# A change to a kernel

A Trainium2 kernel in raw Bass. Each change is traced through the code before it is run; then its result is given, and at the end why.

## The inputs

From the reference program:

~~~python
kernel_name = 'mk_decoder_postln_d1_seqx_r8_0944d7'
~~~

The reference program's inputs, by name, type and shape:

~~~text
x: float32 [4, 256, 256]
ctx_1024: float32 [4, 256, 128]
L0_attn_wq: float32 [256, 256]
L0_attn_bq: float32 [256]
L0_attn_wk: float32 [256, 256]
L0_attn_bk: float32 [256]
L0_attn_wv: float32 [256, 256]
L0_attn_bv: float32 [256]
L0_attn_wg: float32 [256, 256]
L0_attn_bg: float32 [256]
L0_attn_wo: float32 [256, 256]
L0_attn_bo: float32 [256]
L0_attn_gn_w: float32 [256]
L0_attn_gn_b: float32 [256]
L0_attn_gamma: float32 [16]
L0_xattn_in_proj_w: float32 [256, 128]
L0_xattn_conv_w: float32 [256, 4]
L0_xattn_conv_b: float32 [256]
L0_xattn_x_proj_w: float32 [40, 256]
L0_xattn_dt_proj_w: float32 [256, 8]
L0_xattn_dt_proj_b: float32 [256]
L0_xattn_A_log: float32 [256, 16]
L0_xattn_D: float32 [256]
L0_ffn_Wg: float32 [8, 256]
L0_ffn_W1: float32 [896, 256]
L0_ffn_W2: float32 [256, 896]
L0_ffn_W3: float32 [896, 256]
L0_ffn_A1: float32 [8, 32, 256]
L0_ffn_B1: float32 [8, 896, 32]
L0_ffn_A2: float32 [8, 32, 896]
L0_ffn_B2: float32 [8, 256, 32]
L0_ffn_A3: float32 [8, 32, 256]
L0_ffn_B3: float32 [8, 896, 32]
~~~

## The kernel

This version passes the check below. Parts that the changes do not touch are left out, as marked.

~~~python
import concourse.bass as bass
from concourse import mybir
from contextlib import ExitStack
B, S, H = 4, 256, 256
P = 128
NT, NH2 = S // P, H // P
HEADS, DH = 16, 16
GH = P // DH
DI, DS, DR, DC = 256, 16, 8, 4
E, R, F = 8, 32, 896
FM = F // P
EPS = 1e-5
# ... lines 13 to 21 left out
for _n, _w in (("bq", 2), ("bk", 2), ("bg", 2), ("gnw", 2), ("gnb", 2), ("cw", 2 * DC), ("cb", 2),
# ... lines 23 to 37 left out
PER = dict(
# ... lines 39 to 43 left out
    kv_ready=1, sc_ready=8, av_done=4, gn_step=12, gn_pow=1, ro_lin=2, ro_ready=1, xb_ready=1,
# ... lines 45 to 47 left out
    xl_ready=1, am_ready=4, amh_ready=4, aml_ready=4,
# ... lines 49 to 58 left out
GEN_END = [("sc_ready", i + 1) for i in range(8)] + [("gn_step", 6), ("gn_step", 9), ("r1_ready", 1), ("zT_ready", 1)]
# ... lines 60 to 96 left out
def decoder_layer(nc, x, xT, ctxT, vec, rows, gamma, wattn, wssm, wdt, wroute, wff, wsp, out):
# ... lines 98 to 102 left out
    with ExitStack() as ctx:
# ... lines 104 to 127 left out
        def v_(name):
            a, b_ = VEC[name]
            return vec_sb[:, a:b_]
# ... lines 131 to 183 left out
        gavg = sb("gavg", P, 2, 2)
        gsq = sb("gsq", P, 2)
        gvar = sb("gvar", P, 2)
        grs = sb("grs", P, 2)
        gscale = sb("gscale", P, 2)
        gms = sb("gms", P, 2)
        gshift = sb("gshift", P, 2)
# ... lines 191 to 260 left out
        sem = {n: ctx.enter_context(nc.semaphore(n)) for n in PER}
# ... lines 262 to 280 left out
        def need(eng, name, b, n):
            value = (GEN_BASE[b] if name == "gen_filled" else b * PER[name]) + n
            if value > 0:
                eng.wait_ge(sem[name], value + (name in GIVEN))
# ... lines 285 to 416 left out
            spread(B - 1)
            store(B - 1)
            need(sp, "y_out", B, 0)
        @block.gpsimd
        def _(pool):
            pc = sem["pool_const"]
            pool.memset(ident[:], 0.0).then_inc(pc, 1)
            pool.memset(xpad[:], 0.0).then_inc(pc, 1)
            pool.wait_ge(pc, 1)
            pool.affine_select(out=ident[:], in_=ident[:], compare_op=ALU.not_equal, fill=1.0, base=0,
                               pattern=[[-1, P]], channel_multiplier=1).then_inc(pc, 1)
            pool.memset(headblk[:], 1.0).then_inc(pc, 1)
            pool.memset(mhalf[:], -0.5).then_inc(pc, 1)
            pool.memset(decay[:], 0.0).then_inc(pc, 1)
            pool.wait_ge(pc, 4)
            blk = headblk[:].rearrange("p (g r) -> p g r", r=DH)
            pool.affine_select(out=blk, in_=blk, compare_op=ALU.is_ge, fill=0.0, base=0,
                               pattern=[[-DH, GH], [0, DH]], channel_multiplier=1).then_inc(pc, 1)
            pool.memset(spread_raw, 0.0).then_inc(pc, 1)
            pool.wait_ge(pc, 8)
            pool.affine_select(out=blk, in_=blk, compare_op=ALU.is_ge, fill=0.0, base=DH - 1,
                               pattern=[[DH, GH], [0, DH]], channel_multiplier=-1).then_inc(pc, 1)
            pool.memset(vpad[:], 0.0).then_inc(pc, 1)
            pool.memset(geps[:], 0.0).then_inc(pc, 1)
            for e_ in range(E):
                pool.memset(slots8[:, e_:e_ + 1], float(E - e_)).then_inc(pc, 1)
            for i in range(6):
                view = spread_raw[:, min(i, 4) * P:(min(i, 4) + 1) * P].rearrange("q (e r) -> q e r", r=R)
                step, base = (-1, -(E * (i // 2) + 4 * (i % 2))) if i < 4 else (0, -(2 * E + i - 4))
                if i == 5:
                    pool.wait_ge(pc, 16 + E)
                pool.affine_select(out=view, in_=view, compare_op=ALU.not_equal, fill=1.0, base=base,
                                   pattern=[[step, 4], [0, R]], channel_multiplier=1).then_inc(pc, 1)
            pool.wait_ge(pc, 17 + E)
            pool.tensor_scalar_mul(headavg[:], headblk[:], 1.0 / DH).then_inc(pc, 1)
            def drive_unit(b, i):
                j, c = i % 2, i // 2
                if i == 0:
                    need(pool, "du_ready", b, 1)
                if j == 0:
                    need(pool, f"b_in{c % 2}", b - 1, 16 * (c // 2 + 1))
                if i >= RING:
                    need(pool, "y_part", b, i - RING + 2)
                pool.tensor_tensor(ring[:, i % RING], du[:, j].unsqueeze(1).broadcast_to([P, UN, S]),
                                   brow[:, c % 2], ALU.mult).then_inc(sem["drive_ready"], 1)
            def times_c(b, i):
                j, c = i % 2, i // 2
                need(pool, f"c_in{c % 2}", b - 1, 16 * (c // 2 + 1))
                need(pool, "state_ready", b, i + 1)
                need(pool, "out_ready", b, i)
                unit = ring[:, i % RING]
                pool.tensor_tensor(unit, unit, crow[:, c % 2], ALU.mult).then_inc(sem["out_ready"], 1)
            def split_high(c):
                if c == 0:
                    pool.wait_ge(sem["w_raw0"], 16)
                pool.tensor_copy(wflat[:, 0, 0, c * BLOCK:(c + 1) * BLOCK], raw_block(0, c)).then_inc(sem["pool_high"], 1)
            def split_low(w, c):
                cs = slice(c * BLOCK, (c + 1) * BLOCK)
                name, at = HIGH_SEM[w]
                pool.wait_ge(sem[name], at + c + 1)
                pool.tensor_tensor(wflat[:, 1, w, cs], raw_block(w, c), wflat[:, 0, w, cs], ALU.subtract
                                   ).then_inc(sem["w_low"], 1)
            def decayed_queries(b):
                need(pool, "q_ready", b, 2)
                if b == 0:
                    pool.wait_ge(sem["mask_ready"], MASKS)
                pool.tensor_tensor(qd[:], q_sb[:, :, P:], qdec[:], ALU.mult).then_inc(sem["qd_ready"], 1)
            def bias(b):
                need(pool, "xn_in", b, 16)
                if b == 0:
                    pool.wait_ge(sem["w_rows"], 16)
                pool.tensor_tensor(xb[:], xn_sb[:], bo_row.unsqueeze(1).broadcast_to([P, NT, H]), ALU.add
                                   ).then_inc(sem["xb_ready"], 1)
            def root(b, src, dst, ready, n, done):
                need(pool, ready, b, n)
                pool.tensor_tensor(dst[:], src[:], mhalf[:], ALU.pow).then_inc(sem[done], 1)
            def first_times_c(b, i):
                j, c = i % 2, i // 2
                if c in (0, 2):
                    pool.wait_ge(sem[f"c_first{c // 2}"], 16)
# ... lines 497 to 502 stand in the diff
                pool.tensor_tensor(ro[:], rlin[:], gate[:], ALU.mult).then_inc(sem["ro_ready"], 1)
            def first(b, nb):
                need(pool, "u_ready", b, 1)
                bias(b)
                split_high(0)
                split_high(1)
                need(pool, "dt_step", b, 4)
                split_high(2)
                split_high(3)
                decayed_queries(b)
                split_low(0, 0)
                split_low(0, 1)
                for i in range(UNITS):
# ... lines 516 to 521 stand in the diff
                        root(b, ve, rs, "r1_ready", 7, "r1_pow")
                    if i in LOW_POOL:
                        split_low(*LOW_POOL[i])
                root(b, ve, rs, "r2_ready", 9, "r2_pow")
            def stage(b, fb, nb):
# ... lines 527 to 534 stand in the diff
                    drive_unit(b, 1)
                    decayed_queries(b)
                need(pool, "am_ready", fb, 4)
                pool.tensor_tensor(mkT[:, 1], mkT[:, 0], mkT[:, 1], ALU.add).then_inc(sem["mk1_ready"], 1)
                for n, (m, k) in enumerate(MAIN):
# ... lines 540 to 545 stand in the diff
                            root(b, ve, rs, "r1_ready", 7, "r1_pow")
                        for i in SCANS[n]:
                            if i + 2 < UNITS:
                                drive_unit(b, i + 2)
                            if i in ON_POOL:
# ... lines 551 to 556 stand in the diff
                        need(pool, "q3_ready", fb, n + 1)
                        need(pool, "xs_used", fb, max(n - 3, 0))
                        need(pool, "xsum_ready", fb, MAIN[n - 4][0] + 1 if n >= 4 else 0)
                        pool.tensor_tensor(xs[:, n % 4], fq[:, m % 2], ratioT[:], ALU.mult).then_inc(sem["xs_ready"], 1)
                        early = MAIN.index((m, 0))
                        need(pool, "xs_ready", fb, m + 1)
                        if b is not None and m == 0:
                            need(pool, "gate_ready", b, 1)
                        if b is not None and m == 2:
                            need(pool, "av_done", b, 4)
                        pool.tensor_tensor(xsums[m], xs[:, early % 4], xs[:, n % 4], ALU.add
                                           ).then_inc(sem["xsum_ready"], 1)
                    if b is not None and n == 13:
                        root(b, ve, rs, "r2_ready", 9, "r2_pow")
                if b is None:
                    root(fb, ve3, rs3, "r3_ready", 8, "r3_pow")
            pool.wait_ge(pc, CONSTS)
            batches(pool, first, stage)
        @block.scalar
        def _(act):
            act.dma_start(ctx_sb[:], ctxT[0]).then_inc(sem["ctx_in"], 16)
            act.dma_start(gamma_b[:], gamma.partition_broadcast(P)).then_inc(sem["w_gamma"], 16)
            act.dma_start(wattn_sb[:, 0], wattn[:, 0:2 * H].rearrange("p (k n) -> p k n", k=2)).then_inc(sem["w_q"], 16)
            act.wait_ge(sem["w_vec"], 16)
            act.activation(nega[:], v_("alog").rearrange("p (j n) -> p j n", j=2), ACT.Exp).then_inc(sem["act_const"], 1)
            act.wait_ge(sem["dve_const"], 3)
            act.wait_ge(sem["pool_const"], PADDED)
            def decays(b, i):
                j, c = i % 2, i // 2
                if i == 0:
                    need(act, "dt_step", b, 4)
                to = decay_of(b, i)
                if b == 0 or i not in BANKED:
                    need(act, "state_ready", b, {9: 4, 12: 5, 14: 10}.get(i, max(i - 1, 0)) if b > 0 else max(i - 1, 0))
                elif i == BANKED[0]:
                    need(act, "sc_ready", b, 8)
                else:
                    need(act, "out_ready", b, max(k for k in BANKED if k < i) + 1)
                if b > 0 and i in BANKED:
                    act.activation(to[:, :, 0:1], mhalf[:].unsqueeze(2), ACT.Copy, scale=0.0)
                for n in range(UN):
                    s_ = c * UN + n
                    act.activation(to[:, n, 1:], delta[:, j, 1:], ACT.Exp, scale=nega[:, j, s_:s_ + 1]
                                   ).then_inc(sem["decay_ready"], 1)
            def bank(b, name):
                i = g_sc(b) + G_Z if name == "Z" else order(b).index(name)
                need(act, "gen_filled", b, i + 1)
                return v3(gen[gen_at(b, i)][:], S)
            def conv_input(b):
                g = bank(b, "IN")
                need(act, "drive_ready", b, 0)
                for j in range(2):
                    if j == 1:
                        act.activation(xpad[:, :, DC - 1:], g, ACT.Copy).then_inc(sem["conv_in"], 1)
                    act.activation(cv[:, j], g[:, j], ACT.Identity, bias=cbh[:, j:j + 1],
                                   scale=cwh[:, j, DC - 1:DC]).then_inc(sem["conv_in"], 1)
            def conv_tanh(b):
                need(act, "conv_step", b, 6)
                act.activation(cth, cv[:], ACT.Tanh).then_inc(sem["conv_tanh"], 1)
            def queries(b):
                g = bank(b, "Q")
                need(act, "qd_ready", b, 0)
                for t in range(2):
                    act.activation(q_sb[:, t], g[:, t], ACT.Identity, bias=v_("bq")[:, t:t + 1]).then_inc(sem["q_ready"], 1)
            def keys(b):
                if b == 0:
                    act.wait_ge(sem["head_filled"], H_K)
                    g = xf[1]
                else:
                    g = bank(b, "K")
                for t in range(2):
                    act.activation(kT[:, t], g[:, t], ACT.Identity, bias=v_("bk")[:, t:t + 1]).then_inc(sem["k_ready"], 1)
            def low_rank(b):
                g = bank(b, "DBL")
                need(act, "bc_out", b, 0)
                act.activation(dbl[:], g[0:DR + 2 * DS, 0], ACT.Copy).then_inc(sem["dbl_ready"], 1)
            def positive(b, g):
                for j in range(2):
                    act.activation(dt_pos[:, j], g[:, j], ACT.Relu, bias=v_("dtb")[:, j:j + 1]).then_inc(sem["dt_parts"], 1)
            def softplus(b):
                softplus_exp(b)
                softplus_log(b)
            def softplus_exp(b):
                g = bank(b, "DT")
                for j in range(2):
                    act.activation(dt_abs[:, j], g[:, j], ACT.Abs, bias=v_("dtb")[:, j:j + 1]).then_inc(sem["dt_parts"], 1)
                need(act, "dt_parts", b, 2)
                act.activation(dt_e, dt_abs[:], ACT.Exp, scale=-1.0).then_inc(sem["dt_exp"], 1)
            def softplus_log(b):
                need(act, "dt_exp", b, 1)
                act.activation(dt_ln[:], dt_e, ACT.Ln, bias=1.0).then_inc(sem["dt_log"], 1)
            def gate_linear(b):
# ... lines 649 to 654 left out
                for t in range(2):
                    act.activation(glin[:, t], g[:, t], ACT.Identity, bias=bgh[:, t:t + 1], scale=0.5
# ... lines 657 to 663 left out
            def start_y(b):
                for j in range(2):
                    act.activation(yT[:, j], u[:, j], ACT.Copy, scale=v_("D")[:, j:j + 1]).then_inc(sem["y_init"], 1)
# ... lines 667 to 669 left out
            def normed(b, src, dst, ready, done):
                need(act, ready, b, 1)
                for t in range(NT):
                    act.activation(dst[:, t], src[:, t], ACT.Identity, bias=nm[:, t:t + 1], scale=rs[:, t:t + 1]
                                   ).then_inc(sem[done], 1)
            def am_high(fb, which):
                for i in which:
                    need(act, "am_ready", fb, i + 1)
# ... lines 678 to 712 left out
            def spare(s):
# ... lines 714 to 717 left out
                if kind == "K":
# ... lines 719 to 721 left out
                    for t in range(2):
                        act.activation(spare_k[:, t], g[:, t], ACT.Identity, bias=v_("bk")[:, t:t + 1]
                                       ).then_inc(sem["spare_k_ready"], 1)
                else:
                    if turn:
                        act.wait_ge(sem["g_out"], 16)
                    for t in range(2):
                        act.activation(spare_g[:, t], g[:, t], ACT.Identity, bias=bgh[:, t:t + 1], scale=0.5
                                       ).then_inc(sem["spare_g_ready"], 1)
            def norm_lin(b):
                need(act, "gn_step", b, 12)
                for t in range(2):
                    act.activation(rlin[:, t], ret[:, t], ACT.Identity, bias=gshift[:, t:t + 1],
                                   scale=gscale[:, t:t + 1]).then_inc(sem["ro_lin"], 1)
# ... lines 736 to 852 left out
            def stage(b, fb, nb):
                later(b, fb)
                for n in range(len(MAIN)):
# ... lines 856 to 869 left out
                    if n == 10 and b is not None and fb > 0:
                        need(act, "r3_shift", fb - 1, 1)
                        for t in range(NT):
                            act.activation(yo[:, t], r3[:, t], ACT.Identity, bias=nm3[:, t:t + 1], scale=rs3[:, t:t + 1]
# ... lines 874 to 883 left out
        def _(pe):
# ... lines 885 to 1069 left out
            def shrink(fb, n):
# ... lines 1071 to 1075 left out
                if n == 0:
                    need(pe, "am_ready", fb, 4)
# ... lines 1078 to 1140 left out
            def group_mean(b):
                gen_free(b, g_sc(b) + G_MEAN)
                need(pe, "gn_step", b, 5)
                mm(gen[gen_at(b, g_sc(b) + G_MEAN)][:, 0:4], headavg[:], gmv[:].rearrange("p t s -> p (t s)"), start=True, stop=True
                   ).then_inc(sem["gen_filled"], 1)
            def group_var(b):
                gen_free(b, g_sc(b) + G_VAR)
                need(pe, "gn_step", b, 8)
# ... lines 1149 to 1358 left out
        def _(dve):
            dc = sem["dve_const"]
            dve.wait_ge(sem["w_vec"], 16)
            dve.tensor_scalar(bgh[:], v_("bg"), 0.5, None, ALU.mult).then_inc(dc, 1)
            dve.tensor_scalar(cwh[:].rearrange("p j k -> p (j k)"), v_("cw"), 0.5, None, ALU.mult).then_inc(dc, 1)
            dve.tensor_scalar(cbh[:], v_("cb"), 0.5, None, ALU.mult).then_inc(dc, 1)
# ... lines 1365 to 1432 left out
            def positive(b):
# ... lines 1434 to 1436 left out
                for j in range(2):
                    dve.tensor_scalar(dt_pos[:, j], g[:, j], v_("dtb")[:, j:j + 1], 0.0, ALU.add, ALU.max
                                      ).then_inc(sem["dt_parts"], 1)
            def step_small(b):
# ... lines 1441 to 1443 left out
                dve.tensor_tensor(dt_w[:], dt_e, dt_w[:], ALU.subtract).then_inc(sem["dt_step"], 1)
# ... lines 1445 to 1479 left out
                if i - 1 in ON_POOL:
                    need(dve, "out_ready", b, i)
                unit = ring[:, i % RING]
                dve.tensor_tensor(unit, decay_of(b, i) if i in BANKED else unit, crow[:, c % 2], ALU.mult
                                  ).then_inc(sem["out_ready"], 1)
            def decayed(b, i):
                need(dve, "gen_filled", b, g_sc(b) + i + 1)
                need(dve, "av_done", b, i // 2)
                dve.tensor_tensor(sc[:, i % 2].rearrange("p (c a) i -> p c a i", c=2),
                                  gen[gen_at(b, g_sc(b) + i)][:].rearrange("p (c a i) -> p c a i", c=2, a=2),
                                  dmask[:, 2 * i:2 * i + 2].unsqueeze(1).broadcast_to([P, 2, 2, P]),
                                  ALU.mult).then_inc(sem["sc_ready"], 1)
            def masked_inputs(fb, which):
                for i in which:
                    slot = AM_ORDER[i]
                    need(dve, "mk_ready", fb, max(slot % 2, i) + 1 if i < 2 else slot % 2 + 1)
                    if i == 0 and fb == 0:
                        need(dve, "gate_lin", 1, 2)
                    if i >= 2:
                        need(dve, "aml_ready", fb, i - 1)
                    dve.tensor_tensor(am_of(fb, slot)[:], a2p[slot // 2][:], mkT[:, slot % 2], ALU.mult
                                      ).then_inc(sem["am_ready"], 1)
            def low_inputs(fb, which):
                for i in which:
                    need(dve, "amh_ready", fb, i + 1)
                    slot = AM_ORDER[i]
                    dve.tensor_tensor(am[:, 1, slot], am_of(fb, slot)[:], am[:, 0, slot], ALU.subtract
                                      ).then_inc(sem["aml_ready"], 1)
            def norm_stats(b, src, st_, mv_, ve_, ready, n):
                need(dve, ready, b, n)
                for t in range(NT):
                    dve.bn_stats(st_[:, t], src[:, t]).then_inc(sem[ready], 1)
                need(dve, ready, b, n + 2)
                dve.memset(ve_[:], EPS).then_inc(sem[ready], 1)
                for t in range(NT):
                    dve.bn_aggr(mv_[:, t], st_[:, t]).then_inc(sem[ready], 1)
                need(dve, ready, b, n + 5)
                dve.tensor_tensor(ve_[:], mv_[:, :, 1], ve_[:], ALU.add).then_inc(sem[ready], 1)
            def norm_shift(b, mv_, rs_, nm_, pow_, done):
                need(dve, pow_, b, 1)
                dve.scalar_tensor_tensor(nm_[:], mv_[:, :, 0], -1.0, rs_[:], ALU.mult, ALU.mult).then_inc(sem[done], 1)
            def norm_apply(b, src, mv_, rs_, dst, pow_, done):
                need(dve, pow_, b, 1)
                for t in range(NT):
                    dve.tensor_scalar(dst[:, t], src[:, t], mv_[:, t, 0:1], rs_[:, t:t + 1], ALU.subtract, ALU.mult
                                      ).then_inc(sem[done], 1)
            def first_scan(b, i):
                flat = lambda ap: ap.rearrange("p n t -> p (n t)")
                need(dve, "decay_ready", b, UN * (i + 1))
                need(dve, "drive_ready", b, i + 1)
                if i >= RING:
                    need(dve, "y_part", b, i - RING + 2)
                dve.tensor_tensor_scan(flat(ring[:, i % RING]), flat(decay[:, i % 2]), flat(drives[i % 3][:]), 0.0,
                                       ALU.mult, ALU.add).then_inc(sem["state_ready"], 1)
            def first(b, nb):
                conv(b)
                masks(10, HEADS)
                dve.wait_ge(sem["mask_ready"], HEADS)
                dve.wait_ge(sem["w_rows"], 16)
                dve.wait_ge(sem["pool_const"], CONSTS)
                token_values(b)
                query_decays()
                token_keys(b)
                positive(b)
                step_small(b)
                step_sum(b)
                need(dve, "dt_step", b, 4)
                dve.tensor_tensor(du[:], delta[:], u[:], ALU.mult).then_inc(sem["du_ready"], 1)
                chunk_state(b)
                decayed(b, 0)
                decayed(b, 1)
                for i in range(UNITS):
                    first_scan(b, i)
                    if 1 <= i <= 3:
                        decayed(b, 2 * i)
                        decayed(b, 2 * i + 1)
                    if i == 4:
                        group_stats(b)
                        gate_silu(b)
                    if i == 5:
# ... lines 1560 to 1567 stand in the diff
                        attended(b, first_r1)
                    if i == 13:
                        norm_shift(b, mv, rs, nm, "r1_pow", "r1_shift")
                    if i in SPARE_DVE:
                        spare_values(SPARE_DVE[i])
                z_gate(b)
                need(dve, "decay_ready", b, 2 * DS)
                crossed(b)
                norm_stats(b, r2, st, mv, ve, "r2_ready", 3)
                norm_shift(b, mv, rs, nm, "r2_pow", "r2_shift")
                seam(b, nb)
            def seam(b, nb):
                if nb is not None:
                    conv(nb)
                need(dve, "x2T_ready", b, 2)
                dve.tensor_tensor(x2s[:, 1], xf[XF_BANK[X_X2]][:], x2s[:, 0], ALU.subtract).then_inc(sem["xl_ready"], 1)
                route(b, 0)
                route(b, 1)
            def end_sum(fb):
                need(dve, "down_done", fb, 2)
                need(dve, "keep_ready", fb, 1)
                for t in range(NT):
                    dve.scalar_tensor_tensor(r3[:, t], ret[:, t], share[:, t:t + 1], keep[:, t], ALU.mult, ALU.add
                                             ).then_inc(sem["r3_ready"], 1)
            def later(b, fb):
                if fb > 0:
                    end_sum(fb - 1)
                if b == 1:
                    for c in range(1, PER_W):
                        split_low(2, c)
                    gate_silu(b)
                if b is not None:
                    step_small(b)
                if fb > 0 and b is None:
                    norm_stats(fb - 1, r3, st3, mv3, ve3, "r3_ready", 2)
                if fb > 0 and b is None:
                    norm_apply(fb - 1, r3, mv3, rs3, yo, "r3_pow", "y_ready")
                need(dve, "a_filled", fb, 2)
                dve.wait_ge(sem["w_low"], BLOCKS - PER_W + 1)
                masked_inputs(fb, (0, 1))
                if b == 1:
                    step_sum(b)
                    token_values(b)
                if b is not None:
                    token_keys(b)
                if b is not None and fb > 0:
                    step_add(b)
                low_inputs(fb, (0, 1))
                if b is not None:
                    chunk_state(b)
                if b is not None and fb > 0:
                    step_last(b)
                masked_inputs(fb, (2, 3))
                if b is not None:
                    gated_block(fb, 0)
                low_inputs(fb, (2, 3))
                if b is not None:
                    decayed(b, 0)
                    decayed(b, 1)
                    gated_block(fb, 1)
            def last_norm(fb):
                need(dve, "r3_pow", fb, 1)
                dve.scalar_tensor_tensor(nm3[:], mv3[:, :, 0], -1.0, rs3[:], ALU.mult, ALU.mult
                                         ).then_inc(sem["r3_shift"], 1)
            def group_stats(b):
                need(dve, "av_done", b, 4)
                for t in range(2):
                    dve.bn_stats(gst[:, t], ret[:, t]).then_inc(sem["gn_step"], 1)
                need(dve, "gn_step", b, 2)
                dve.memset(geps[:, :, 1], EPS).then_inc(sem["gn_step"], 1)
                for t in range(2):
                    dve.bn_aggr(gmv[:, t], gst[:, t]).then_inc(sem["gn_step"], 1)
            def group_mean(b):
                need(dve, "gen_filled", b, g_sc(b) + G_MEAN + 1)
                dve.tensor_tensor(gavg[:], gen[gen_at(b, g_sc(b) + G_MEAN)][:, 0:4].rearrange("p (t s) -> p t s", t=2), geps[:],
                                  ALU.add).then_inc(sem["gn_step"], 1)
                need(dve, "gn_step", b, 6)
                dve.tensor_tensor(gdev[:], gmv[:, :, 0], gavg[:, :, 0], ALU.subtract).then_inc(sem["gn_step"], 1)
                need(dve, "gn_step", b, 7)
                dve.tensor_tensor(gsq[:], gdev[:], gdev[:], ALU.mult).then_inc(sem["gn_step"], 1)
# ... lines 1648 to 1660 stand in the diff
                dve.tensor_tensor(r1[:], g, xb[:], ALU.add).then_inc(sem["r1_ready"], 1)
                norm_stats(b, r1, st, mv, ve, "r1_ready", 1)
            def z_gate(b):
                need(dve, "z_tanh", b, 1)
                dve.scalar_tensor_tensor(zs[:], zth[:], 1.0, x1[:], ALU.add, ALU.mult).then_inc(sem["r2_ready"], 1)
            def crossed(b):
                need(dve, "y_part", b, UNITS + 1)
                need(dve, "zT_ready", b, 1)
                dve.tensor_tensor(r2[:], acc[:], zT[:], ALU.mult).then_inc(sem["r2_ready"], 1)
                need(dve, "r2_ready", b, 2)
                dve.tensor_tensor(r2[:], r2[:], x1[:], ALU.add).then_inc(sem["r2_ready"], 1)
            def split_high(w, c):
                if c == 0:
                    dve.wait_ge(sem[f"w_raw{w}"], 16)
                dve.tensor_copy(wflat[:, 0, w, c * BLOCK:(c + 1) * BLOCK], raw_block(w, c)
                                ).then_inc(sem[HIGH_SEM[w][0]], 1)
            def split_low(w, c):
                cs = slice(c * BLOCK, (c + 1) * BLOCK)
                name, at = HIGH_SEM[w]
                dve.wait_ge(sem[name], at + c + 1)
                dve.tensor_tensor(wflat[:, 1, w, cs], raw_block(w, c), wflat[:, 0, w, cs], ALU.subtract
                                  ).then_inc(sem["dve_low"], 1)
            def gated_block(fb, n):
                o = xf[xf_bank(fb, X_MAIN + n)]
                need(dve, "th_ready", fb, n + 1)
                dve.scalar_tensor_tensor(fs[:, n % 2], fth[:, n % 2], 1.0, o[:, 0], ALU.add, ALU.mult
                                         ).then_inc(sem["s_ready"], 1)
                need(dve, "s_ready", fb, n + 1)
                m, k = MAIN[n]
                if k == 0:
                    need(dve, "xs_used", fb, max(n - 3, 0))
                    need(dve, "xsum_ready", fb, MAIN[n - 4][0] + 1 if n >= 4 else 0)
                    product = xs[:, n % 4]
                else:
                    need(dve, "xs_ready", fb, max(m - 1, 0))
                    product = fq[:, m % 2]
                dve.tensor_tensor(product, fs[:, n % 2], o[:, 1], ALU.mult).then_inc(sem["q3_ready"], 1)
            def stage(b, fb, nb):
                later(b, fb)
                for n in range(len(MAIN)):
                    units = SCANS[n] if b is not None else []
                    if b is not None and n in (3, 4):
                        decayed(b, 2 * n - 2)
                        decayed(b, 2 * n - 1)
                    if b is not None and n == 2:
                        gated_block(fb, n)
                        if b > 1:
                            gate_silu(b)
                    if units:
                        scan(b, units[0])
                    last = n == 11
                    if units and not last:
                        times_c(b, units[0])
                    if b is not None and n == 1:
                        decayed(b, 2)
                        decayed(b, 3)
                    if b is not None and n == 7 and fb > 0:
                        norm_stats(fb - 1, r3, st3, mv3, ve3, "r3_ready", 2)
                    if b is not None and n == 9 and fb > 0:
                        last_norm(fb - 1)
                    if b is None or n > 2:
                        gated_block(fb, n)
                    if units and last:
                        norm_shift(b, mv, rs, nm, "r1_pow", "r1_shift")
                    if b is not None and n == 12:
                        times_c(b, UNITS - 1)
                    for i in units[1:]:
                        scan(b, i)
                        times_c(b, i)
                    if b is not None:
                        if n == 4:
                            group_stats(b)
                        if n == 5:
# ... lines 1734 to 1741 stand in the diff
                        if n == 12:
                            z_gate(b)
                        if n == 13:
                            crossed(b)
                            second_input(fb, 0)
                            norm_stats(b, r2, st, mv, ve, "r2_ready", 3)
                    elif n == 13:
                        second_input(fb, 0)
                if b is not None:
                    norm_shift(b, mv, rs, nm, "r2_pow", "r2_shift")
                second_input(fb, 1)
                need(dve, "a2_ready", fb, 2)
                dve.tensor_tensor(a2m[:, 0], a2m[:, 0], a2m[:, 1], ALU.add).then_inc(sem["a2_ready"], 1)
                route(fb, 2)
                if b is not None:
                    seam(b, nb)
                else:
                    end_sum(fb)
                    norm_stats(fb, r3, st3, mv3, ve3, "r3_ready", 2)
                    norm_apply(fb, r3, mv3, rs3, yo, "r3_pow", "y_ready")
            def second_input(fb, k):
                need(dve, "xs_used", fb, len(MAIN) - 1 + k)
                need(dve, "mk1_ready", fb, 1)
                dve.tensor_tensor(a2m[:, k], a2p[k][:], mkT[:, k], ALU.mult).then_inc(sem["a2_ready"], 1)
            def route(b, part_):
                step = [(0, 4, 16)[part_]]
                def did(ins):
                    step[0] += 1
                    ins.then_inc(sem["rt_step"], 1)
                    need(dve, "rt_step", b, step[0])
                wide = lambda ap: ap.unsqueeze(2).broadcast_to([P, NT, E])
                slots = slots8[:].unsqueeze(1).broadcast_to([P, NT, E])
                if part_ == 0:
                    need(dve, "xf_filled", b, X_LG + 1)
                    logits = xf[XF_BANK[X_LG]][:, 0, 0:NT * E].rearrange("p (t e) -> p t e", t=NT)
                    did(dve.tensor_reduce(t1[:], logits, AX.X, ALU.max))
                    dve.tensor_tensor(lg[:], logits, wide(t1[:]), ALU.subtract).then_inc(sem["lg_ready"], 1)
                    need(dve, "lg_ready", b, 1)
                    did(dve.scalar_tensor_tensor(eq[:], lg[:], 0.0, slots, ALU.is_equal, ALU.mult))
                    did(dve.tensor_reduce(t1[:], eq[:], AX.X, ALU.max))
                    did(dve.tensor_tensor(mk0, eq[:], wide(t1[:]), ALU.is_equal))
                if part_ == 1:
                    need(dve, "lg_exp", b, 1)
                    did(dve.tensor_reduce(top[:, :, 0], le[:], AX.X, ALU.max))
                    did(dve.scalar_tensor_tensor(pr[:], mk0, -4.0, le[:], ALU.mult, ALU.add))
                    did(dve.tensor_reduce(top[:, :, 1], pr[:], AX.X, ALU.max))
                    did(dve.tensor_tensor(eq[:], pr[:], wide(top[:, :, 1]), ALU.is_equal))
                    did(dve.tensor_tensor(eq[:], eq[:], slots, ALU.mult))
                    did(dve.tensor_reduce(t1[:], eq[:], AX.X, ALU.max))
                    did(dve.tensor_tensor(mk1[:], eq[:], wide(t1[:]), ALU.is_equal))
                    did(dve.tensor_tensor(md, mk1[:], mk0, ALU.subtract))
                    did(dve.reciprocal(t2[:], top[:, :, 0]))
                    did(dve.tensor_tensor(ratio[:], top[:, :, 1], t2[:], ALU.mult))
                    did(dve.tensor_copy(ratio_high.bitcast(f32r), ratio[:]))
                    did(dve.tensor_tensor(ratio_low, ratio[:], ratio_high, ALU.subtract))
                if part_ == 2:
                    did(dve.tensor_tensor(t1[:], top[:, :, 0], top[:, :, 1], ALU.add))
                    did(dve.reciprocal(t2[:], t1[:]))
                    did(dve.scalar_tensor_tensor(share[:], top[:, :, 0], 0.5, t2[:], ALU.mult, ALU.mult))
            batches(dve, first, stage)
def kernel(**inputs):
    import numpy as np
    import concourse.bacc as bacc
    from concourse import mybir
    from concourse.bass_utils import run_bass_kernel_spmd
    a = {k: np.asarray(v) for k, v in inputs.items()}
    g = lambda n: a["L0_" + n]
    def cols(m):
        m = m.reshape(m.shape[0], -1)
        return m.reshape(-1, P, m.shape[1]).transpose(1, 0, 2).reshape(P, -1)
    flatT = lambda m: m.reshape(-1, m.shape[-1]).T
    vecs = np.concatenate([cols(g(n)) for n in ("attn_bq", "attn_bk", "attn_bg", "attn_gn_w", "attn_gn_b", "xattn_conv_w",
                                                "xattn_conv_b", "xattn_dt_proj_b", "xattn_D", "xattn_A_log")], axis=1)
    rows = np.stack([g("attn_bv"), g("attn_bo")])
    wattn = np.concatenate([cols(g(n)) for n in ("attn_wq", "attn_wk", "attn_wv", "attn_wg", "attn_wo")], axis=1)
    wssm = np.concatenate([flatT(g("xattn_in_proj_w")), cols(flatT(g("xattn_x_proj_w")))], axis=1)
    lora = lambda m: m.transpose(0, 2, 1).reshape(E * R, -1)
    wff = np.concatenate([cols(m) for m in (
        flatT(g("ffn_A1")), flatT(g("ffn_A3")), flatT(g("ffn_A2")), flatT(g("ffn_W2")), lora(g("ffn_B2")))], axis=1)
    x = a["x"]
# ... lines 1822 to 1836 left out
~~~

## The check

Each version is built for the chip and then run in the instruction-level simulator with its race detector on. The run must end, and the outputs must be finite and agree with the reference within bounds. A version can fail by a data race, a semaphore race, a deadlock, NaN or inf, wrong values, a read of memory that it has not written, or a refusal by the build. The simulator fills memory that was never written with NaN and refuses most reads of bytes that still belong to an earlier tile.

## Change 1, to the kernel above

~~~diff
--- before.py
+++ after.py
@@ -497,6 +497,13 @@
                 need(pool, "state_ready", b, i + 1)
                 unit = ring[:, i % RING]
                 pool.tensor_tensor(unit, unit, first_c[:, c * UN:(c + 1) * UN], ALU.mult).then_inc(sem["out_ready"], 1)
+            def group_scale(b):
+                need(pool, "gn_pow", b, 1)
+                pool.tensor_tensor(gscale[:], grs[:], v_("gnw"), ALU.mult).then_inc(sem["gn_step"], 1)
+                need(pool, "gn_step", b, 10)
+                pool.tensor_tensor(gms[:], gscale[:], gavg[:, :, 0], ALU.mult).then_inc(sem["gn_step"], 1)
+                need(pool, "gn_step", b, 11)
+                pool.tensor_tensor(gshift[:], v_("gnb"), gms[:], ALU.subtract).then_inc(sem["gn_step"], 1)
             def gated(b):
                 need(pool, "ro_lin", b, 2)
                 need(pool, "gate_ready", b, 1)
@@ -516,6 +523,7 @@
                     first_times_c(b, i)
                     if i == 6:
                         root(b, gvar, grs, "gn_step", 9, "gn_pow")
+                        group_scale(b)
                     if i == 9:
                         gated(b)
                     if i == 12:
@@ -527,8 +535,6 @@
                 if fb > 0 and b is None:
                     root(fb - 1, ve3, rs3, "r3_ready", 8, "r3_pow")
                 if b is not None:
-                    need(pool, "am_ready", fb, 1)
-                    bias(b)
                     need(pool, "dt_step", b, 4)
                     pool.tensor_tensor(du[:], delta[:], u[:], ALU.mult).then_inc(sem["du_ready"], 1)
                     drive_unit(b, 0)
@@ -540,6 +546,7 @@
                     if b is not None:
                         if n == 7:
                             root(b, gvar, grs, "gn_step", 9, "gn_pow")
+                            group_scale(b)
                         if n == 8:
                             gated(b)
                         if n == 11:
@@ -551,6 +558,8 @@
                                 times_c(b, i)
                         if n == 8 and fb > 0:
                             root(fb - 1, ve3, rs3, "r3_ready", 8, "r3_pow")
+                        if n == 3:
+                            bias(b)
                     if k == 1:
                         if m == 0:
                             need(pool, "rw_ready", fb, 1)
@@ -1560,8 +1569,6 @@
                         group_mean(b)
                     if i == 7:
                         group_var(b)
-                    if i == 8:
-                        group_scale(b)
                     if i in HIGH_DVE:
                         split_high(*HIGH_DVE[i])
                     if i == 12:
@@ -1648,13 +1655,6 @@
             def group_var(b):
                 need(dve, "gen_filled", b, g_sc(b) + G_VAR + 1)
                 dve.tensor_tensor(gvar[:], gen[gen_at(b, g_sc(b) + G_VAR)][:, 0:2], gavg[:, :, 1], ALU.add).then_inc(sem["gn_step"], 1)
-            def group_scale(b):
-                need(dve, "gn_pow", b, 1)
-                dve.tensor_tensor(gscale[:], grs[:], v_("gnw"), ALU.mult).then_inc(sem["gn_step"], 1)
-                need(dve, "gn_step", b, 10)
-                dve.tensor_tensor(gms[:], gscale[:], gavg[:, :, 0], ALU.mult).then_inc(sem["gn_step"], 1)
-                need(dve, "gn_step", b, 11)
-                dve.tensor_tensor(gshift[:], v_("gnb"), gms[:], ALU.subtract).then_inc(sem["gn_step"], 1)
             def attended(b, r1):
                 g = bank(b, G_OUT, H)
                 need(dve, "xb_ready", b, 1)
@@ -1734,8 +1734,6 @@
                             group_mean(b)
                         if n == 6:
                             group_var(b)
-                        if n == 7:
-                            group_scale(b)
                         if n == 10:
                             need(dve, "decay_ready", b, 2 * DS)
                             attended(b, r1)
~~~

### Trace

1. Hunks in order.
 - Pool gains `group_scale(b)`: three `tensor_tensor` ops writing `gscale`, `gms`, `gshift`, each incrementing `gn_step`.
 - Pool `first`: the call goes after `root(b, gvar, grs, "gn_step", 9, "gn_pow")` at i == 6.
 - Pool `stage` head: `need(pool, "am_ready", fb, 1)` and `bias(b)` go.
 - Pool `stage`, n == 7: `group_scale(b)` after the root.
 - Pool `stage`, n == 3: `bias(b)` after the scans (`xn_sb`, `xb`, `xb_ready`).
 - DVE `first`, i == 8: call removed.
 - DVE definition removed.
 - DVE `stage`, n == 7: call removed.

2. Count of `gn_step`, with `PER` value 12. DVE `group_stats` gives 2 (`bn_stats`) + 1 (`memset`) + 2 (`bn_aggr`) = 5. `group_mean` gives `gavg` 6, `gdev` 7, `gsq` 8. `group_var` gives 9. Pool now gives `gscale` 10, `gms` 11, `gshift` 12. The total per batch stays 12. The scalar engine's `need(act, "gn_step", b, 12)` has the same targets: 12, 24, 36, 48.

3. Operands of the new ops. All are SBUF tensors of shape [P, 2]: `grs`, `gscale`, `gms` and `gshift` are declared `sb(..., P, 2)`, and `gavg[:, :, 0]` is a strided [P, 2] view. `v_("gnw")` and `v_("gnb")` are two-column slices of `vec_sb`. None is in PSUM, which GpSimd cannot reach according to the Trainium skill's PSUM page. Mult and subtract with two tensor inputs are forms Pool already uses, as in `gated` and `split_low`.

4. Does Pool see its inputs?
 - `grs` comes from Pool's own root, and `need(pool, "gn_pow", b, 1)` waits on that completion.
 - `gms` reads `gscale` after the wait on 10, and `gshift` reads `gms` after the wait on 11. So no step relies on Pool issue order, which the GPSIMD page warns is no barrier between cores.
 - `gavg` was written at increment 6, and the root waited for 9.
 - `vec_sb` arrives by DMA under `w_vec`, and Pool shows no wait on it here. DVE begins with `dve.wait_ge(sem["w_vec"], 16)`, and all its `gn_step` increments follow that. Pool's wait for 9 inherits the ordering.

5. Can increments of two engines confuse a wait on `gn_step`? Take batch 0: Pool takes the value from 9 to 12, and DVE's next increment is `group_stats(1)`, at n == 4 of the stage with b = 1. If it could run while the count was 10, then `need(act, "gn_step", 0, 12)` could be met wrongly. Before `group_stats(1)`, DVE runs `attended(0)`, which fetches `bank(b, G_OUT, H)`, the output projection. That value depends on `ro`, written by Pool's `gated(0)`. `gated(0)` waits `need(pool, "ro_lin", b, 2)`, and `norm_lin` raises `ro_lin` only after `gn_step` 12. The PE lines for the projection are left out, but the data itself must take this path, and neither version changes it. The same chain holds for b = 2 and 3, with `attended(b)` at n == 10 and the next `group_stats` a stage later. DVE's wait for 14 in batch 1 therefore starts from 12 complete.

6. Overwrites in the next batch.
 - `gscale` and `gshift` of b+1 are written by Pool. The reader `norm_lin(b)` finished before `gated(b)` passed its `ro_lin` wait, and `gated(b)` is earlier on Pool's queue.
 - `gavg(b+1)` is written by DVE after `attended(b)`, so after Pool's `gms(b)`.
 - `gvar(b+1)` is written by DVE on the same chain, after the root that read `gvar(b)`.
 - `grs(b+1)` is written by Pool's root after the wait on `gn_step` 9 of b+1, past all of step 5's chain.

7. Waits lost from DVE: `gn_pow` 1, `gn_step` 10 and 11. What followed them? In `first`, i == 8 onward holds scans and `attended`. In `stage`, n == 7 onward holds `norm_stats(fb - 1, ...)`, `last_norm`, gated blocks and scans. These name `st3`, `mv3`, `ve3`, `ring` and `fs`, none of which the root or `group_scale` touches. The `r3_pow` wait in `last_norm` is its own, and `attended` keeps `xb_ready` and the bank wait.

8. Could Pool now stall? `group_scale` waits only on Pool's own increments, with 9 already reached. In `stage`, DVE raises 9 at n == 6, before anything that needs Pool's n == 7 results. In `first`, `group_var` at DVE i == 7 feeds Pool's i == 6, and that wait existed before. DVE's i == 7 needs drives only up to what was already required, and `group_scale` adds no foreign wait. `gn_step` 12 is reached with no DVE action after 9.

9. The moved `bias(b)`: is `xb` overwritten while DVE reads the previous one? Example b = 1, fb = 0. `attended(0)` reads `xb` as `dve.tensor_tensor(r1[:], g, xb[:], ALU.add)`. The old guard was `am_ready` fb, 1. Pool now passes `need(pool, "am_ready", fb, 4)` before the loop over `MAIN`, so at n == 3 a stronger value is held. DVE raises `am_ready(0)` in `later(1, 0)`, after `attended(0)`, whose result `norm_stats` waited for through `r1_ready`. For b = 3, fb = 2, the chain is identical.

10. What did the removed `am_ready` fb, 1 protect besides `xb`? Next on Pool is the write of `du`, behind `need(pool, "dt_step", b, 4)`. For b = 1, DVE runs `step_sum(b)` after `masked_inputs(fb, (0, 1))`. For b = 2 and 3, `step_add` and `step_last` also follow it. If the fourth `dt_step` comes from those, `am_ready` 2 is already implied. The bodies are left out, but `first` calls `step_small` then `step_sum` and waits for 4, which matches `step_sum` or `step_last` ending the count. The early ring slots in `drive_unit(b, 0)` stay behind `du_ready`, so they keep the same ordering.

11. Does later `xb_ready` close a cycle? Its printed consumer is DVE `attended` at n == 10. Pool reaches the end of n == 3 needing DVE's `q3_ready`, states and masks only up to about n == 3. For n == 3 itself, the bias is ahead of the `k == 1` part. In `stage`, `bias` sits in the `b is not None` block, so the last stage with b = None skips it. Each batch gets one increment, matching `xb_ready=1`.

12. Source side of `bias`: `need(pool, "xn_in", b, 16)` still guards `xn_sb`. The load of the next `xn_sb` and its wait are in the left-out sync block. If that wait is on `xb_ready`, it now passes later. A cycle would need such a wait ahead of a `b_in` or `c_in` load that Pool needs before n == 3, and no printed line shows one.

13. Weighing. No printed line gives a race, a wrong count or a cycle. The riskiest new access is Pool's write of `xb` at n == 3, closed by `need(pool, "am_ready", fb, 4)`. Next is the shared `gn_step`, closed through `need(pool, "ro_lin", b, 2)` and DVE's wait for the projection bank. The residual risk is a hang through the unseen sync queue. The forecast is that the version passes.

Verdict before the run: it passes the check (chance of passing: 84 in 100).

### Result

The version passed the check.

## Why change 1 passed

A near version deadlocked:

~~~text
DeadlockException: Deadlock detected!
simulate(): machine quiescent with 25 timeline(s) still parked — deadlock:
  core 0 I-127: parked on SemWait { wait: SyncWait { sync_type: semaphore, id: 122, ant_name: Some("out_ready"), wait_mode: sem_ge_imm, wait_value: Some(18), wait_reg: None }, receive_overhead_ns: 0 }
  core 0 I-1356: parked on SemWait { wait: SyncWait { sync_type: semaphore, id: 121, ant_name: Some("state_ready"), wait_mode: sem_ge_imm, wait_value: Some(19), wait_reg: None }, receive_overhead_ns: 8 }
[cut]
~~~

From that version to this one:

~~~diff
--- before.py
+++ after.py
@@ -547,5 +547,5 @@
                         if n == 7:
                             root(b, gvar, grs, "gn_step", 9, "gn_pow")
-                        group_scale(b)
+                            group_scale(b)
                         if n == 8:
                             gated(b)
~~~

The easiest place to break is the placement of the new Pool call. `group_scale(b)` opens with `need(pool, "gn_pow", b, 1)`, and in the stages the only line that raises `gn_pow` is Pool's own `root(b, gvar, grs, "gn_step", 9, "gn_pow")` under `if n == 7:`. In the passing version the call sits inside that branch, directly after the root. The increment is therefore already issued when Pool waits, and the call adds exactly three to `gn_step` in each batch.

The near version had the call one level out, so it ran on every trip. In the first stage with b = 1, at n == 0, Pool waits for `gn_pow` 1 + 1 = 2 while only batch 0's root has run. The root that would give 2 stands later on the same queue, so Pool never moves.

The message's printed part names `out_ready` 18 and `state_ready` 19, not `gn_pow`; it is cut. With 16 units a batch these are likely the waits for the second output and the third state of batch 1. Pool drives units 0 and 1 before the loop, but `drive_unit(b, i + 2)` comes after the blocked call, so a third state cannot appear. The deciding rule comes from the code: an in-order queue cannot pass a wait that only its own later instruction meets.

On a chip. No chip run of this version is shown, and a pass in the simulator leaves that open.

The trace in hindsight. The forecast was right. Step 8 decided it: `group_scale` waits only on Pool's own earlier increments, with `gn_step` 9 reached before the root. Step 1 placed the stage call under n == 7, and step 2's recount of 12 per batch holds for one call per batch. Steps 5, 10 and 12 rested partly on left-out lines: the output projection, the bodies that end `dt_step`, and the sync queue's `xn_sb` load. The pass settles, in the simulator, the open doubt of step 12 about a hang through that queue. The trace did not ask what would happen if the call ran on other trips, which is the case that the near version shows.

To carry over. When a block that waits on a semaphore moves onto the engine that also raises it, check by indentation and loop trip that the raising instruction comes first on that queue for the same batch, and that the block runs exactly once per batch.
